# A change to a kernel

A Trainium2 kernel in Tile. Each change is traced through the code before it is run; then its result is given, and at the end why.

## The inputs

From the reference program:

~~~python
kernel_name = 'mk_xattn_ffn_d4_seqx_r4_b090d6'
~~~

The reference program's inputs, by name, type and shape:

~~~text
x: float32 [2, 1024, 256]
ctx_1024: float32 [2, 77, 256]
fside_Bx16xSxS2_0: float32 [2, 16, 1024, 77]
mask_Bx1xS2_ik0: int32 [2, 1, 77]
mask_Bx1xSxS2_bf0: bool [2, 1, 1024, 77]
L0_xattn_Wq: float32 [1024, 256]
L0_xattn_bq: float32 [1024]
L0_xattn_Wk: float32 [1024, 256]
L0_xattn_bk: float32 [1024]
L0_xattn_Wv: float32 [1024, 256]
L0_xattn_bv: float32 [1024]
L0_xattn_Wo: float32 [256, 1024]
L0_xattn_bo: float32 [256]
L0_ffn_W_in: float32 [256, 1024]
L0_ffn_b_in: float32 [1024]
L0_ffn_W_out: float32 [1024, 256]
L0_ffn_b_out: float32 [256]
L1_xattn_Wq: float32 [256, 256]
L1_xattn_Wk: float32 [256, 256]
L1_xattn_Wv: float32 [256, 256]
L1_xattn_Wo: float32 [256, 256]
L1_xattn_W1: float32 [1024, 256]
L1_xattn_b1: float32 [1024]
L1_xattn_W2: float32 [256, 1024]
L1_xattn_b2: float32 [256]
L1_xattn_g1: float32 [256]
L1_xattn_be1: float32 [256]
L1_xattn_g2: float32 [256]
L1_xattn_be2: float32 [256]
L1_ffn_ln1_g: float32 [256]
L1_ffn_ln1_b: float32 [256]
L1_ffn_w_qkv: float32 [256, 768]
L1_ffn_b_qkv: float32 [768]
L1_ffn_w_o: float32 [256, 256]
L1_ffn_b_o: float32 [256]
L1_ffn_ln2_g: float32 [256]
L1_ffn_ln2_b: float32 [256]
L1_ffn_gate_w: float32 [256, 8]
L1_ffn_gate_b: float32 [8]
L1_ffn_W1: float32 [8, 256, 1024]
L1_ffn_b1: float32 [8, 1024]
L1_ffn_W2: float32 [8, 1024, 256]
L1_ffn_b2: float32 [8, 256]
L2_ffn_Wg: float32 [256, 8]
L2_ffn_bg: float32 [8]
L2_ffn_W1: float32 [8, 256, 1024]
L2_ffn_b1: float32 [8, 1024]
L2_ffn_W2: float32 [8, 1024, 256]
L2_ffn_b2: float32 [8, 256]
L3_xattn_wq: float32 [256, 256]
L3_xattn_bq: float32 [256]
L3_xattn_wk: float32 [256, 256]
L3_xattn_bk: float32 [256]
L3_xattn_wv: float32 [256, 256]
L3_xattn_bv: float32 [256]
L3_xattn_wo: float32 [256, 256]
L3_xattn_bo: float32 [256]
L3_ffn_Wr: float32 [256, 8]
L3_ffn_br: float32 [8]
L3_ffn_W1: float32 [8, 256, 1024]
L3_ffn_W2: float32 [8, 1024, 256]
~~~

## The kernel

This version passes the check below. Parts that the changes do not touch are left out, as marked.

~~~python
from contextlib import ExitStack
import concourse.bass as bass
import concourse.tile as tile
from concourse import bass_isa, mybir
from concourse.masks import make_identity
from concourse._compat import with_exitstack
F32 = mybir.dt.float32
F32R = mybir.dt.float32r
I32 = mybir.dt.int32
U8 = mybir.dt.uint8
AF = mybir.ActivationFunctionType
ALU = mybir.AluOpType
AX = mybir.AxisListType
PSUM = bass.MemoryType.PSUM
P = 128
B, S, D = 2, 1024, 256
SK = 77
T = B * S
NT = T // P
NB = 4
TB = T // NB
NC = D // P
FF = 1024
NF = FF // P
E = 8
EPS = 1e-5
MAGIC = 12582912.0
@with_exitstack
def tile_layers(ctx: ExitStack, tc: tile.TileContext, a, out: bass.AP):
    nc = tc.nc
    const = ctx.enter_context(tc.tile_pool(name="const", bufs=1))
    resid = ctx.enter_context(tc.tile_pool(name="resid", bufs=1))
    rowp = ctx.enter_context(tc.tile_pool(name="rows", bufs=3))
    wbig = ctx.enter_context(tc.tile_pool(name="wbig", bufs=4))
    small = ctx.enter_context(tc.tile_pool(name="small", bufs=2))
    x_sb = resid.tile([P, NT, D], F32, name="x_sb")
    z_sb = resid.tile([P, NT, D], F32, name="z_sb")
    zT = resid.tile([P, 2, NC, T], F32R, name="zT")
    def big(name):
        w = wbig.tile([P, 2 * FF], F32, tag="wbig", name="w_" + name)
        w = w.rearrange("p (c f) -> p c f", f=a[name].shape[-1])
        nc.sync.dma_start(w, a[name].rearrange("(c p) f -> p c f", p=P))
        return w
    def big_expert(name, e):
        w = wbig.tile([P, 2 * FF], F32, tag="wbig", name=f"w_{name}_{e}")
        w = w.rearrange("p (c f) -> p c f", f=a[name].shape[-1])
        nc.sync.dma_start(w, a[name][e].rearrange("(c p) f -> p c f", p=P))
        return w
    def mid(name, pool, **kw):
        k, n = a[name].shape
        w = pool.tile([P, k // P, n], F32, name="w_" + name, **kw)
        nc.sync.dma_start(w, a[name].rearrange("(c p) f -> p c f", p=P))
        return w
    def column(name):
        shape = list(a[name].shape)
        t = const.tile(shape, F32, name="c_" + name)
        nc.scalar.dma_start(t, a[name])
        return t
    def row(name, dtype=F32):
        n = a[name].shape[-1]
        t = rowp.tile([P, n], dtype, tag=f"row{n}", name="r_" + name)
        nc.scalar.dma_start(t, a[name].partition_broadcast(P))
        return t
# ... lines 64 to 67 left out
    ctxT = const.tile([P, NC, B * SK], F32, name="ctxT")
# ... lines 69 to 71 left out
    ident = const.tile([P, P], F32, name="ident")
    make_identity(nc, ident)
    rank = const.tile([P, E], F32, name="rank")
# ... lines 75 to 77 left out
    def f32(ap):
        return ap.bitcast(F32)
    def split(hi, lo, src):
        nc.scalar.copy(hi, src)
        nc.vector.tensor_sub(lo, src, f32(hi))
    def split_biased(hi, lo, src, bias):
        nc.scalar.activation(hi, src, AF.Identity, bias=bias)
        nc.vector.scalar_tensor_tensor(lo, src, bias, f32(hi), ALU.add, ALU.subtract)
    def split_tile(pool, src, name, **kw):
        w = pool.tile([P, 2] + list(src.shape[1:]), F32R, name=name, tag=name, **kw)
        split(w[:, 0], w[:, 1], src)
        return w
    def mm3(ps, pairs):
        steps = [m for (lh, ll), (rh, rl) in pairs for m in ((lh, rh), (lh, rl), (ll, rh))]
        for n, (l, r) in enumerate(steps):
            nc.tensor.matmul(ps, l, r, start=(n == 0), stop=(n == len(steps) - 1))
    def parts(w, *idx):
        return tuple(w[(slice(None), p) + idx] for p in range(2))
    def zparts(c, cols):
        return parts(zT, c, cols)
    def stats(src, tiles):
        n = len(tiles)
        mv = small.tile([P, n, 2], F32, tag="mv", name="mv", bufs=4)
        for j, t in enumerate(tiles):
            st = small.tile([P, 6], F32, tag="st", name="st", bufs=4)
            nc.vector.bn_stats(st, src[:, t, :])
            nc.vector.bn_aggr(mv[:, j, :], st)
        v = small.tile([P, n], F32, tag="var", name="var", bufs=4)
        nc.vector.tensor_scalar(v, mv[:, :, 1], EPS, None, ALU.add)
        y = small.tile([P, n], F32, tag="rstd", name="rstd", bufs=4)
        u = small.tile([P, n], F32, tag="rstd_u", name="rstd_u", bufs=4)
# ... lines 109 to 115 left out
        return mv, y
    def normalise(dst, src, t, j, st):
        mv, rstd = st
        nc.vector.tensor_scalar(
            dst, src[:, t, :], mv[:, j, 0:1], rstd[:, j : j + 1], ALU.subtract, ALU.mult
        )
    def flip(psum, src, i, evac):
        for c in range(NC):
            ps = psum.tile([P, TB], F32, tag="mm", name="ps_t")
            for j in range(4):
                nc.tensor.transpose(
                    ps[:, j * P : (j + 1) * P], src[:, j, c * P : (c + 1) * P], ident
                )
            evac(zparts(c, slice(i * TB, (i + 1) * TB)), ps, c)
    def layernorm_T(src, keep=None, g=None, b=None):
        with tc.tile_pool(name="ps_ln", bufs=3, space=PSUM) as psum, tc.tile_pool(
            name="ln", bufs=2
        ) as tmp:
            for i in range(NB):
                st = stats(src, range(4 * i, 4 * i + 4))
                if keep is None:
                    zb = tmp.tile([P, 4, D], F32, tag="zb", name="zb")
                else:
                    zb = keep[:, 4 * i : 4 * i + 4, :]
                for j in range(4):
                    normalise(zb[:, j, :], src, 4 * i + j, j, st)
                def plain(dst, ps, c):
                    split(*dst, ps)
                def affine(dst, ps, c):
                    t = tmp.tile([P, TB], F32, tag="aff", name="aff")
                    nc.vector.tensor_scalar(
                        t, ps, g[:, c : c + 1], b[:, c : c + 1], ALU.mult, ALU.add
                    )
                    split(*dst, t)
                flip(psum, zb, i, plain if g is None else affine)
    def add_row(dst, r):
        for t in range(NT):
            nc.gpsimd.tensor_add(dst[:, t, :], dst[:, t, :], r)
    bout0 = row("L0_b_out")
    with tc.tile_pool(name="l0", bufs=1) as l0, tc.tile_pool(
        name="l0ps", bufs=2, space=PSUM
    ) as ps0, tc.tile_pool(name="l0pk", bufs=1, space=PSUM) as psk:
        kT = l0.tile([P, NF, B * SK], F32, name="kT0")
        vT = l0.tile([P, NF, B * SK], F32, name="vT0")
        for dst, w, bias in ((kT, WkT, bk0), (vT, WvT, bv0)):
            for f in range(NF):
                ps = psk.tile([P, 512], F32, tag="mm", name="ps_kv")
# ... lines 163 to 170 left out
                nc.vector.tensor_scalar(
                    dst[:, f, :], ps[:, : B * SK], bias[:, f : f + 1], None, ALU.add
                )
        G = l0.tile([P, 2, NC, B * SK], F32R, name="G0")
        for c in range(NC):
            ps = psk.tile([P, 512], F32, tag="mm", name="ps_g")
# ... lines 177 to 188 left out
        for b in range(B):
            keys = slice(b * SK, (b + 1) * SK)
            ps = psk.tile([P, 512], F32, tag="mm", name="ps_vo")
            for f in range(NF):
# ... lines 193 to 195 left out
            vo = l0.tile([P, D], F32, tag="vo", name="vo", bufs=2)
            nc.scalar.dma_start(vo[SK : SK + 1, :], a["L0_bo"])
            vraw = l0.tile([P, D], F32, tag="vraw", name="vraw", bufs=2)
            nc.scalar.copy(vraw[:SK], ps[:SK, :D])
            psb = psk.tile([P, 512], F32, tag="mm", name="ps_bq")
# ... lines 201 to 204 left out
            bqk = l0.tile([P, 1], F32, tag="bqk", name="bqk", bufs=2)
            nc.vector.tensor_copy(bqk[:SK], psb[:SK, :1])
            sc = ps0.tile([P, S], F32, tag="sc", name="sc0", bufs=1)
            for h in range(2):
                cols = slice(b * S + h * 512, b * S + (h + 1) * 512)
                mm3(
                    sc[:SK, h * 512 : (h + 1) * 512],
                    [(parts(G, c, keys), zparts(c, cols)) for c in range(NC)],
                )
            mx = l0.tile([P, 1], F32, tag="mx", name="mx0", bufs=2)
            nc.vector.tensor_reduce(mx[:SK], sc[:SK], AX.X, ALU.max)
            top = l0.tile([P, 1], F32, tag="top", name="top0", bufs=2)
            nc.vector.tensor_add(top[:SK], mx[:SK], bqk[:SK])
            nb = l0.tile([P, 1], F32, tag="nb", name="nb0", bufs=2)
            nc.vector.tensor_scalar(nb[:SK], bqk[:SK], top[:SK], scale, ALU.subtract, ALU.mult)
            pr = l0.tile([P, S], F32, tag="pr", name="pr0", bufs=2)
            nc.gpsimd.memset(pr[64:P], 1.0)
            sm = l0.tile([P, 1], F32, tag="sm", name="sm0", bufs=2)
            nc.scalar.activation(
                pr[:SK], sc[:SK], AF.Exp, bias=nb[:SK], scale=scale, accum_out=sm[:SK]
            )
            nc.vector.reciprocal(sm[:SK], sm[:SK])
            nc.vector.tensor_scalar(vo[:SK], vraw[:SK], sm[:SK], None, ALU.mult)
            for t in range(0, NT // B, 2):
                po = ps0.tile([P, 2, D], F32, tag="po", name="po0")
# ... lines 230 to 239 left out
    def scales(s, inv, amax, top):
        nc.vector.tensor_scalar(amax, amax, 1e-8, None, ALU.max)
        nc.vector.reciprocal(s, amax)
        nc.vector.tensor_scalar(s, s, top, None, ALU.mult)
        nc.vector.tensor_scalar(inv, amax, 1.0 / top, None, ALU.mult)
    def whole_amax(parts_):
        m = small.tile([P, 1], F32, tag="am1", name="am1")
        nc.vector.tensor_reduce(m, parts_, AX.X, ALU.max)
        r = small.tile([P, 1], F32, tag="am2", name="am2")
        nc.gpsimd.partition_all_reduce(r, m, P, bass_isa.ReduceOp.max)
        return r
    def round_to(dst, src, s):
        nc.vector.tensor_scalar(dst, src, s, MAGIC, ALU.mult, ALU.add)
        nc.vector.tensor_scalar(dst, dst, MAGIC, None, ALU.subtract)
    with tc.tile_pool(name="f0", bufs=1) as f0, tc.tile_pool(
        name="f0ps", bufs=6, space=PSUM
    ) as psf:
        wam = f0.tile([P, NF], F32, name="wam")
        nc.vector.tensor_reduce(wam, Win_fd, AX.X, ALU.max, apply_absolute_value=True)
        ws = f0.tile([P, NF], F32, name="ws")
        wi = f0.tile([P, NF], F32, name="wi")
# ... lines 261 to 263 left out
        Win = wbig.tile([P, NC, FF], F32R, tag="wbig", name="Win_q")
        for c in range(NC):
            for h in range(2):
                ps = psf.tile([P, 512], F32, tag="mm", name="ps_w")
# ... lines 268 to 274 left out
        oam = f0.tile([P, NF], F32, name="oam")
        nc.vector.tensor_reduce(oam, Wout, AX.X, ALU.max, apply_absolute_value=True)
        os_ = f0.tile([P, NF], F32, name="os")
        oi = f0.tile([P, NF], F32, name="oi")
        scales(os_, oi, oam, 127.0)
        Woq = wbig.tile([P, NF, D], F32R, tag="wbig", name="Wout_q")
# ... lines 281 to 284 left out
        zam = f0.tile([P, NT], F32, name="zam")
# ... lines 286 to 297 left out
        xs = f0.tile([P, 1], F32, name="xs")
        xi = f0.tile([P, 1], F32, name="xi")
        scales(xs, xi, am, 32767.0)
        def rounded(dst, ps, c):
            t = f0.tile([P, TB], F32, tag="zr", name="zr", bufs=3)
            round_to(t, ps, xs)
            split(*dst, t)
        for i in range(NB):
            flip(psf, z_sb[:, 4 * i : 4 * i + 4, :], i, rounded)
        hs = f0.tile([P, NF], F32, name="hs")
        nc.vector.tensor_scalar(hs, wi, xi, None, ALU.mult)
        add_row(x_sb, bout0)
        hT = f0.tile([P, NF, T], F32, name="hT0")
        ham = f0.tile([P, NF], F32, name="ham")
        for f in range(NF):
            for i in range(NB):
                ps = psf.tile([P, 512], F32, tag="mm", name="ps_h")
# ... lines 315 to 333 left out
        qs = f0.tile([P, 1], F32, name="qs")
        qi = f0.tile([P, 1], F32, name="qi")
        scales(qs, qi, am, 32767.0)
        for i in range(2 * NB):
# ... lines 338 to 340 left out
            hq = f0.tile([P, 2, NF, 256], F32R, tag="hq", name="hq", bufs=1)
# ... lines 342 to 346 left out
            for j in range(2):
                po = psf.tile([P, 512], F32, tag="mm", name="ps_o")
# ... lines 349 to 360 left out
    def context_attention(res, wq, wk, wv, wo, bq, bk, bv, score, scale=1.0):
        with tc.tile_pool(name="ca", bufs=1) as ca, tc.tile_pool(
            name="cw", bufs=3
        ) as cw, tc.tile_pool(name="ca_s", bufs=2, space=PSUM) as ps_s, tc.tile_pool(
            name="ca_t", bufs=1, space=PSUM
        ) as ps_t, tc.tile_pool(name="ca_m", bufs=2, space=PSUM) as ps_m:
            head_mask = ca.tile([P, 8], F32, name="head_mask")
            nc.sync.dma_start(head_mask, a["head_mask"])
            key_mask = ca.tile([P, 3, 4], F32, name="key_mask")
# ... lines 370 to 372 left out
            kD = ca.tile([P, 2, 2, B, 8, SK], F32R, name="kD")
            for s in range(2):
                ps = ps_m.tile([P, 512], F32, tag="mm", name="ps_k")
# ... lines 376 to 383 left out
                ks = ca.tile([P, 2, B * SK], F32R, tag="ks", name="ks", bufs=2)
# ... lines 385 to 397 left out
            vD = ca.tile([P, B, 3, 4, 4, 17], F32, name="vD")
            ctxR = ca.tile([P, NC, B, 4, SK], F32, name="ctxR")
            for j in range(4):
                nc.gpsimd.tensor_copy(
                    ctxR[:, :, :, j, :], ctxT.rearrange("p c (b k) -> p c b k", b=B)
                )
            for b in range(B):
                for ch in range(3):
                    n = min(P, 4 * SK - ch * P)
                    ps = ps_m.tile([P, 512], F32, tag="mm", name="ps_v")
# ... lines 408 to 415 left out
                    vb = ca.tile([P, D], F32, tag="vb", name="vb", bufs=2)
                    if bv is None:
                        nc.scalar.copy(vb[:n], ps[:n, :D])
                    else:
                        nc.vector.tensor_add(vb[:n], ps[:n, :D], bv[:n])
                    mask = key_mask[:n, ch]
# ... lines 422 to 428 left out
            for i in range(NB):
                b = i // (NB // B)
                qT = cw.tile([P, 2, 2, TB], F32R, tag="qT", name="qTc", bufs=2)
                for s in range(2):
                    ps = ps_m.tile([P, 512], F32, tag="mm", name="ps_q")
                    mm3(
                        ps,
                        [
                            (parts(wqs, c, slice(s * P, (s + 1) * P)), zparts(c, slice(i * TB, (i + 1) * TB)))
                            for c in range(NC)
                        ],
                    )
                    if bq is None:
                        split(qT[:, 0, s], qT[:, 1, s], ps)
                    else:
                        split_biased(qT[:, 0, s], qT[:, 1, s], ps, bq[:, s : s + 1])
                for jt in range(4):
                    t = 4 * i + jt
                    toks = slice(jt * P, (jt + 1) * P)
                    side = score(cw, t, None, None, None)
                    po = ps_m.tile([P, 4, 4, 17], F32, tag="mm", name="ps_av")
                    for s in range(2):
                        sp = ps_s.tile([P, 2, 512], F32, tag="s", name="ps_s")
# ... lines 452 to 457 left out
                        sc = cw.tile([P, 8, SK], F32, tag="sc", name="sc", bufs=5)
                        score(cw, t, s, (sp, sc), side)
                        mx = cw.tile([P, 8, 1], F32, tag="mx", name="mx", bufs=6)
                        nc.vector.tensor_reduce(mx[:, :, 0], sc, AX.X, ALU.max)
                        nc.gpsimd.tensor_sub(sc, sc, mx.to_broadcast([P, 8, SK]))
                        nc.scalar.activation(sc, sc, AF.Exp, scale=scale)
                        tp = ps_t.tile([P, 6, P], F32, tag="t", name="ps_pt")
                        pT = cw.tile([P, 6, P], F32, tag="pT", name="pT", bufs=3)
                        for g in range(2):
                            flat = sc[:, 4 * g : 4 * g + 4, :].rearrange("p j k -> p (j k)")
                            for ch in range(3):
                                n = min(P, 4 * SK - ch * P)
                                nc.tensor.transpose(
                                    tp[:n, 3 * g + ch, :], flat[:, ch * P : ch * P + n], ident
                                )
                        for g in range(2):
                            copy = nc.vector.tensor_copy if g else nc.scalar.copy
                            copy(pT[:, 3 * g : 3 * g + 2, :], tp[:, 3 * g : 3 * g + 2, :])
                        n = 4 * SK - 2 * P
# ... lines 477 to 487 left out
                    rs = cw.tile([P, 4, 4, 1], F32, tag="rs", name="rs")
                    nc.vector.reciprocal(rs, po[:, :, :, 16:17])
                    o = cw.tile([P, 4, 4, 16], F32, tag="o", name="oc")
                    nc.vector.tensor_mul(o, po[:, :, :, 0:16], rs.to_broadcast([P, 4, 4, 16]))
                    project_out(cw, ps_m, o.rearrange("p g j d -> p (g j d)"), wo_, res, t)
    def project_out(pool, psum, o, wo, res, t):
        tp = psum.tile([P, 512], F32, tag="mm", name="ps_ot")
        for c in range(NC):
            nc.tensor.transpose(tp[:, c * P : (c + 1) * P], o[:, c * P : (c + 1) * P], ident)
        oT = pool.tile([P, D], F32, tag="oT", name="oT", bufs=2)
        nc.scalar.copy(oT, tp[:, :D])
        ps = psum.tile([P, 512], F32, tag="mm", name="ps_wo")
        for c in range(NC):
            nc.tensor.matmul(
                ps[:, :D], oT[:, c * P : (c + 1) * P], wo[:, c, :], start=(c == 0), stop=(c == NC - 1)
            )
        nc.vector.tensor_add(res[:, t, :], ps[:, :D], res[:, t, :])
    FB = 256
    class Hidden:
        def __init__(self, pool, psum, act):
            self.pool, self.psum, self.act, self.last = pool, psum, act, None
        def block(self, i, w1, bias, w2, use):
            hT = self.pool.tile([P, 2, NF, FB], F32R, tag="hT", name="hT")
            for f in range(0, NF, 2):
                ps = self.psum.tile([P, 2, FB], F32, tag="h", name="ps_h")
                h = self.pool.tile([P, 2, FB], F32, tag="h", name="h32", bufs=2)
                for j in range(2):
                    mm3(
                        ps[:, j, :],
                        [
                            (parts(w1, c, slice((f + j) * P, (f + j + 1) * P)), zparts(c, slice(i * FB, (i + 1) * FB)))
                            for c in range(NC)
                        ],
                    )
                if bias is None:
                    nc.scalar.activation(h, ps, self.act)
                else:
                    for j in range(2):
                        nc.scalar.activation(h[:, j], ps[:, j], self.act, bias=bias[:, f + j : f + j + 1])
                nc.vector.tensor_copy(hT[:, 0, f : f + 2], h)
                nc.vector.tensor_sub(hT[:, 1, f : f + 2], h, f32(hT[:, 0, f : f + 2]))
            self.flush()
            self.last = (i, hT, w2, use)
        def flush(self):
            if self.last is None:
                return
            i, hT, w2, use = self.last
            self.last = None
            for j in range(2):
                po = self.psum.tile([P, 512], F32, tag="o", name="ps_o")
                mm3(
                    po[:, :D],
                    [(parts(hT, f, slice(j * P, (j + 1) * P)), parts(w2, f)) for f in range(NF)],
                )
                use(2 * i + j, po[:, :D])
    def experts(name, first, act, bias, ew, following=None, store=False):
        with tc.tile_pool(name="moe", bufs=2) as pool, tc.tile_pool(
            name="moeps", bufs=4, space=PSUM
        ) as psum:
            hid = Hidden(pool, psum, act)
            r1, r2 = first
            for e in range(E):
                w1, w2 = split_tile(pool, r1, "w1s"), split_tile(pool, r2, "w2s", bufs=1)
                if e + 1 < E:
                    r1, r2 = big_expert(name + "_W1", e + 1), big_expert(name + "_W2", e + 1)
                elif following is not None:
                    r1, r2 = big_expert(following + "_W1", 0), big_expert(following + "_W2", 0)
                def use(t, po, e=e):
                    nc.vector.scalar_tensor_tensor(
                        x_sb[:, t, :], po, ew[:, t, e : e + 1], x_sb[:, t, :], ALU.mult, ALU.add
                    )
                    if store and e == E - 1:
                        nc.sync.dma_start(out_dram[:, t, :], x_sb[:, t, :])
                for i in range(T // FB):
                    hid.block(i, w1, None if bias is None else bias[:, e, :], w2, use)
            hid.flush()
            return r1, r2
    def gate_logits(w, bias_row):
        lg = gtile("lg")
        with tc.tile_pool(name="gps", bufs=1, space=PSUM) as psum:
            ws = gates.tile([P, NC, 2, E], F32R, name="g_ws")
            split(ws[:, :, 0], ws[:, :, 1], w)
            ps = psum.tile([P, NT, 2, E], F32, name="ps_g")
# ... lines 571 to 582 left out
    def gtile(name, last=E):
        return gates.tile([P, NT, last], F32, tag=name, name="g_" + name)
    def wide(t):
        return t.to_broadcast([P, NT, E])
    def first_equal(values, to, name):
        sel, rk = gtile(name), gtile("rk", 1)
        nc.vector.tensor_tensor(sel, values, wide(to), ALU.is_equal)
        nc.vector.tensor_mul(sel, sel, rank.unsqueeze(1).to_broadcast([P, NT, E]))
        nc.vector.tensor_reduce(rk[:, :, 0], sel, AX.X, ALU.max)
        nc.vector.tensor_tensor(sel, sel, wide(rk), ALU.is_equal)
        return sel
    def row_max(values, name):
        mx = gtile(name, 1)
        nc.vector.tensor_reduce(mx[:, :, 0], values, AX.X, ALU.max)
        return mx
    def expert_bias(ew, b2):
        with tc.tile_pool(name="eb", bufs=1) as pool, tc.tile_pool(
            name="ebps", bufs=3, space=PSUM
        ) as psum:
            ewT = pool.tile([E, T], F32, name="ewT")
            for i in range(NB):
                ps = psum.tile([P, TB], F32, tag="mm", name="ps_ew")
# ... lines 605 to 607 left out
            for t in range(0, NT, 2):
                ps = psum.tile([P, 2, D], F32, tag="mm", name="ps_eb")
# ... lines 610 to 617 left out
    b1x = column("L1x_b1")
    layernorm_T(x_sb, keep=z_sb)
    add_row(x_sb, be2)
    def score_bias(pool, t, s, tiles, side):
        if s is None:
            fb = pool.tile([P, 16, SK], F32, tag="fb", name="fb", bufs=2)
            nc.gpsimd.dma_start(fb, a["fside"][t * P : (t + 1) * P])
            return fb
        sp, sc = tiles
# ... lines 627 to 636 left out
    context_attention(
        z_sb, "L1x_WqT", "L1x_WkT", "L1x_WvT", "L1x_WoT", None, None, None, score_bias
    )
    layernorm_T(z_sb, g=g1, b=be1)
    add_row(z_sb, b2x)
    with tc.tile_pool(name="f1", bufs=2) as pool, tc.tile_pool(
        name="f1ps", bufs=4, space=PSUM
    ) as psum:
        w1, w2 = split_tile(pool, W1x, "w1s"), split_tile(pool, W2x, "w2s")
        first = big_expert("L1f_W1", 0), big_expert("L1f_W2", 0)
        hid = Hidden(pool, psum, AF.Gelu)
        for i in range(T // FB):
            hid.block(
                i, w1, b1x, w2, lambda t, po: nc.vector.tensor_add(z_sb[:, t, :], po, z_sb[:, t, :])
            )
        hid.flush()
    for i in range(NB):
        st = stats(z_sb, range(4 * i, 4 * i + 4))
        for j in range(4):
            t = 4 * i + j
            normalise(z_sb[:, t, :], z_sb, t, j, st)
            nc.gpsimd.tensor_mul(z_sb[:, t, :], z_sb[:, t, :], g2)
            nc.vector.tensor_add(x_sb[:, t, :], x_sb[:, t, :], z_sb[:, t, :])
    ga, ba, gb, bb = (column(f"L1f_{n}") for n in ("ln1_g", "ln1_b", "ln2_g", "ln2_b"))
    bq1, bk1, b11 = column("L1f_bq"), column("L1f_bk"), column("L1f_b1")
# ... lines 662 to 664 left out
    for i in range(NB):
        st = stats(x_sb, range(4 * i, 4 * i + 4))
        for j in range(4):
            normalise(z_sb[:, 4 * i + j, :], x_sb, 4 * i + j, j, st)
    layernorm_T(z_sb, g=ga, b=ba)
    add_row(z_sb, bo1)
    with tc.tile_pool(name="sa", bufs=1) as sa, tc.tile_pool(
        name="sa_p", bufs=3
    ) as sp_, tc.tile_pool(name="sa_s", bufs=3, space=PSUM) as ps_s, tc.tile_pool(
        name="sa_o", bufs=1, space=PSUM
    ) as ps_o, tc.tile_pool(name="sa_m", bufs=1, space=PSUM) as ps_m:
        sel = sa.tile([P, 4, P], F32R, name="sel")
        sel_raw = wbig.tile([P, 4, P], F32, tag="wbig", name="sel_raw")
        nc.sync.dma_start(sel_raw, a["sel"])
        nc.scalar.copy(sel, sel_raw)
        ones_at = sa.tile([P, 2], F32, name="ones_at")
        nc.sync.dma_start(ones_at, a["ones_at"])
        wq1, wk1, wv1 = (
            split_tile(sa, mid(f"L1f_{n}", sp_, tag="pT", bufs=2), n + "s") for n in ("wq", "wk", "wv")
        )
        wo1 = mid("L1f_wo", sa)
        nm = sa.tile([P, 8, P], F32R, name="nm")
        nc.gpsimd.memset(f32(nm), 0.0)
        def rows_of(g):
            return slice(64 * g, 64 * g + 64)
        def values(b):
            vf = sa.tile([P, 8, 16 * 17 + 15], F32, tag="v", name="vs", bufs=2)
            nc.gpsimd.memset(vf, 1.0)
            v = vf[:, :, : 16 * 17].rearrange("p t (h d) -> p t h d", d=17)
            for t in range(8):
                ps = ps_m.tile([P, 512], F32, tag="mm", name="ps_v1")
                toks = slice(b * S + t * P, b * S + (t + 1) * P)
                mm3(ps[:, :D], [(zparts(c, toks), parts(wv1, c)) for c in range(NC)])
                nc.vector.tensor_add(
                    v[:, t, :, 0:16],
                    ps[:, :D].rearrange("p (h d) -> p h d", d=16),
                    bv1.rearrange("p (h d) -> p h d", d=16),
                )
            return vf
        def project_heads(b, s):
            qk = []
            for w, bias in ((wq1, bq1), (wk1, bk1)):
                d = wbig.tile([P, 2, S], F32R, tag="wbig", name="qk")
                for h in range(2):
                    ps = ps_m.tile([P, 512], F32, tag="mm", name="ps_qk")
                    cols = slice(b * S + h * 512, b * S + (h + 1) * 512)
                    mm3(
                        ps,
                        [(parts(w, c, slice(s * P, (s + 1) * P)), zparts(c, cols)) for c in range(NC)],
                    )
                    dh = slice(h * 512, (h + 1) * 512)
                    split_biased(d[:, 0, dh], d[:, 1, dh], ps, bias[:, s : s + 1])
                qk.append(d)
            return qk
        class Four:
            def __init__(self, b, s, qk, vf, o):
                self.s, self.vf, self.o, self.Q, self.K = s, vf, o, [], []
                for u in range(2):
                    rows = slice(64 * (s % 2) + 32 * u, 64 * (s % 2) + 32 * u + 32)
                    for w, src in enumerate(qk):
                        ps = ps_s.tile([P, 2, 512], F32, tag="s", name="ps_sel")
                        for h in range(2):
                            for p in range(2):
                                nc.tensor.matmul(
                                    ps[:, h, :],
                                    sel[rows, 2 * w + p, :],
                                    src[rows, p, h * 512 : (h + 1) * 512],
                                    start=(p == 0),
                                    stop=(p == 1),
                                )
                        d = sp_.tile([P, S], F32R, tag="qk"[w] + str(u), name="stack", bufs=2)
                        flat = ps.rearrange("p h n -> p (h n)")
                        if w == 0:
                            nc.scalar.copy(d, flat)
                        else:
                            nc.scalar.activation(d, flat, AF.Identity, bias=ones_at[:, u : u + 1])
                        (self.K if w else self.Q).append(d)
                self.m = sp_.tile([P, 8, 2, 2], F32, tag="m", name="m1")
            def maxima(self, t, u):
                pss = [ps_s.tile([P, 2, 512], F32, tag="s", name="ps_s1") for _ in range(2)]
                for h in range(2):
                    for g in range(2):
                        nc.tensor.matmul(
                            pss[g][:, h, :],
                            self.Q[u][rows_of(g), t * P : (t + 1) * P],
                            self.K[u][rows_of(g), h * 512 : (h + 1) * 512],
                            start=True,
                            stop=True,
                        )
                for g in range(2):
                    nc.vector.tensor_reduce(
                        self.m[:, t, g, u : u + 1], pss[g], AX.XY, ALU.max, negate=True
                    )
            def put_maxima(self):
                at = nm.rearrange("p t (g r) -> p t g r", g=2)[:, :, :, 48:52].rearrange(
                    "p t g (u two) -> p t g u two", two=2
                )
                nc.vector.tensor_copy(at[..., 0], self.m)
                nc.vector.tensor_sub(at[..., 1], self.m, f32(at[..., 0]))
                ps = ps_s.tile([P, 8, P], F32, tag="s", name="ps_nm")
                for t in range(8):
                    nc.tensor.transpose(ps[:, t, :], f32(nm[:, t, :]), ident)
                for u in range(2):
                    nc.vector.tensor_add(self.Q[u], ps.rearrange("p t n -> p (t n)"), f32(self.Q[u]))
            def weights(self, h, k):
                s = self.s
                if k == 0:
                    self.po = ps_o.tile([P, 512], F32, tag="o", name="ps_av1")
                po = self.po
                pT = sp_.tile([P, 4, 512], F32, tag="pT", name="pT1", bufs=2)
                for u in range(2):
                    ps = ps_s.tile([P, 2, 512], F32, tag="s", name="ps_s2")
                    for g in range(2):
                        nc.tensor.matmul(
                            ps[:, g, :],
                            self.K[u][rows_of(g), k * P : (k + 1) * P],
                            self.Q[u][rows_of(g), h * 512 : (h + 1) * 512],
                            start=True,
                            stop=True,
                        )
                    nc.scalar.activation(pT[:, 2 * u : 2 * u + 2, :], ps, AF.Exp, scale=0.25)
                for g in range(4):
                    at = 17 * (4 * s + g)
                    nc.tensor.matmul(
                        po[32 * g : 32 * g + 32, :],
                        self.vf[:, k, at : at + 32],
                        pT[:, g, :],
                        start=(k == 0),
                        stop=(k == 7),
                    )
                if k < 7:
                    return
                oT = sp_.tile([P, 512], F32, tag="oT1", name="oT1", bufs=1)
                nc.scalar.copy(oT, po)
                tp = ps_m.tile([P, 4, 4, 32], F32, tag="mm", name="ps_on")
                for j in range(4):
                    nc.tensor.transpose(
                        tp[:, j].rearrange("p g d -> p (g d)"), oT[:, j * P : (j + 1) * P], ident
                    )
                rs = sp_.tile([P, 4, 4, 1], F32, tag="rs", name="rs1")
                nc.vector.reciprocal(rs, tp[:, :, :, 16:17])
                nc.vector.tensor_mul(
                    self.o[:, 4 * h : 4 * h + 4, s * 64 : (s + 1) * 64].rearrange(
                        "p j (g d) -> p j g d", d=16
                    ),
                    tp[:, :, :, 0:16],
                    rs.to_broadcast([P, 4, 4, 16]),
                )
        now = None
        for n in range(4 * B + 1):
            nxt = None
            if n < 4 * B:
                b, s = n // 4, n % 4
                if s == 0:
                    vf = values(b)
                    o = sa.tile([P, 8, D], F32, tag="o", name="os1", bufs=1)
                if s % 2 == 0:
                    qk = project_heads(b, s // 2)
                nxt = Four(b, s, qk, vf, o)
            for i in range(16):
                if now is not None:
                    now.weights(i // 8, i % 8)
                if nxt is not None and i < 12:
                    for j in range(4 * i // 3, 4 * (i + 1) // 3):
                        nxt.maxima(j // 2, j % 2)
                    if i == 11:
                        nxt.put_maxima()
            if now is not None and n % 4 == 0:
                for t in range(8):
                    project_out(sp_, ps_m, now.o[:, t, :], wo1, z_sb, 2 * n - 8 + t)
            now = nxt
    layernorm_T(z_sb, g=gb, b=bb)
    for t in range(NT):
        nc.gpsimd.tensor_add(x_sb[:, t, :], x_sb[:, t, :], z_sb[:, t, :])
    with tc.tile_pool(name="gates", bufs=1) as gates:
        lg = gate_logits(gw1, gb1)
# ... lines 841 to 856 left out
        expert_bias(ew, b21)
        first = experts("L1f", first, AF.Relu, b11, ew, following="L2f")
    mask_i = row("mask_ik", I32)
    negk = const.tile([P, B * SK], F32, name="negk")
# ... lines 861 to 863 left out
    with tc.tile_pool(name="l2", bufs=3) as pool, tc.tile_pool(
        name="l2ps", bufs=2, space=PSUM
    ) as psum:
        ctx_sb = pool.tile([SK, B, D], F32, bufs=1, name="ctx_sb")
        nc.sync.dma_start(ctx_sb, a["ctx"].rearrange("b k d -> k b d"))
        ctxS = pool.tile([P, 2, NC, B * SK], F32R, bufs=1, name="ctxS")
        split(ctxS[:, 0], ctxS[:, 1], ctxT)
        for i in range(NB):
            b = i // (NB // B)
            keys = slice(b * SK, (b + 1) * SK)
            ps = psum.tile([P, 4, SK + 1], F32, tag="s", name="ps_s")
            at = 0 if b == 0 else b * SK - 1
            for j in range(4):
                t = 4 * i + j
                mm3(
                    ps[:, j, :],
                    [
                        (zparts(c, slice(t * P, (t + 1) * P)), parts(ctxS, c, slice(at, at + SK + 1)))
                        for c in range(NC)
                    ],
                )
            sc = pool.tile([P, 4, SK], F32, tag="sc", name="sc2")
            nc.vector.scalar_tensor_tensor(
                sc,
                ps[:, :, b * SK - at : (b + 1) * SK - at],
                1.0 / 16.0,
                negk[:, keys].unsqueeze(1).to_broadcast([P, 4, SK]), ALU.mult, ALU.add
            )
            mx = pool.tile([P, 4, 1], F32, tag="mx", name="mx2")
# ... lines 893 to 895 left out
            rs = pool.tile([P, 4], F32, tag="rs", name="rs2")
            nc.vector.tensor_reduce(rs, sc, AX.X, ALU.add)
            nc.vector.reciprocal(rs, rs)
            tp = psum.tile([P, 4, P], F32, tag="t", name="ps_t2")
            for j in range(4):
                nc.tensor.transpose(tp[:SK, j, :], sc[:, j, :], ident)
            pT = pool.tile([SK, 4, P], F32, tag="pT", name="pT2")
            nc.scalar.copy(pT, tp[:SK])
            for j in range(4):
                t = 4 * i + j
                po = psum.tile([P, 512], F32, tag="o", name="ps_o2")
# ... lines 907 to 913 left out
    with tc.tile_pool(name="gates", bufs=1) as gates:
# ... lines 915 to 919 left out
        expert_bias(ew, b22)
        first = experts("L2f", first, AF.Relu, b12, ew, following="L3f")
    bq3, bk3 = column("L3x_bq"), column("L3x_bk")
    bv3, bo3 = row("L3x_bv"), row("L3x_bo")
    layernorm_T(x_sb)
    add_row(x_sb, bo3)
    neg_c = const.tile([P, 1], F32, name="neg_c")
    nc.vector.memset(neg_c, -4e9)
    def score_masked(pool, t, s, tiles, side):
        if s is None:
            mb = pool.tile([P, SK], U8, tag="mb", name="mb")
            nc.gpsimd.dma_start(mb, a["mask_bf"][t * P : (t + 1) * P])
            return mb
        sp, sc = tiles
        nc.scalar.copy(sc.rearrange("p (g h) k -> p g (h k)", g=2), sp[:, :, : 4 * SK])
        nc.vector.copy_predicated(
            sc,
            side.unsqueeze(1).to_broadcast([P, 8, SK]),
            neg_c.unsqueeze(1).to_broadcast([P, 8, SK]),
        )
# ... lines 940 to 944 left out
    with tc.tile_pool(name="gates", bufs=1) as gates:
# ... lines 946 to 954 left out
        nc.vector.tensor_mul(ew, s1, wide(m1))
        experts("L3f", first, AF.Gelu, None, ew, store=True)
def _constants():
    import numpy as np
    sel = np.zeros((4, 2, 16, 4, 2, 64), np.float32)
    for w, places in enumerate(((0, 32), (16,), (0, 16), (32,))):
        for at in places:
            for g in range(2):
                for d in range(16):
                    sel[:, g, d, w, g, at + d] = 1
    ones_at = np.zeros((2, 64, 2), np.float32)
    for u in range(2):
        ones_at[:, 48 + 2 * u : 50 + 2 * u, u] = 1
    head_mask = np.zeros((P, 8), np.float32)
    head_mask[np.arange(P), np.arange(P) // 16] = 1
    key_mask = np.zeros((3 * P, 4), np.float32)
    key_mask[np.arange(4 * SK), np.arange(4 * SK) // SK] = 1
    return {
        "sel": sel.reshape(P, 4, P),
        "ones_at": ones_at.reshape(P, 2),
        "head_mask": head_mask,
        "key_mask": key_mask.reshape(3, P, 4).transpose(1, 0, 2),
    }
def _layout(i):
    import numpy as np
    i = {k: np.asarray(v) for k, v in i.items()}
    def part(v):
        return v.reshape(-1, P).T
    def line(v):
        return v.reshape(1, -1)
    def chunks(w):
        return w.reshape(2, P, -1).transpose(1, 0, 2)
    def per_expert(v):
        return v.reshape(E, NF, P).transpose(2, 0, 1)
    qkv, bqkv = i["L1_ffn_w_qkv"], i["L1_ffn_b_qkv"]
    r = {
        "x": i["x"].reshape(T, D),
        "ctx": i["ctx_1024"],
        "ctxT": i["ctx_1024"].reshape(B * SK, D).T,
        "fside": i["fside_Bx16xSxS2_0"].transpose(0, 2, 1, 3).reshape(T, 16, SK),
        "mask_ik": line(i["mask_Bx1xS2_ik0"]),
        "mask_bf": i["mask_Bx1xSxS2_bf0"].reshape(T, SK),
        "L0_Wq": i["L0_xattn_Wq"],
        "L0_WkT": i["L0_xattn_Wk"].T,
# ... lines 999 to 1033 left out
        "L1f_gate_b": line(i["L1_ffn_gate_b"]),
        "L1f_W1": i["L1_ffn_W1"],
        "L1f_b1": per_expert(i["L1_ffn_b1"]),
        "L1f_W2": i["L1_ffn_W2"],
        "L1f_b2": i["L1_ffn_b2"],
        "L2f_Wg": chunks(i["L2_ffn_Wg"]),
# ... lines 1040 to 1057 left out
    r.update(_constants())
    return {k: np.ascontiguousarray(v) for k, v in r.items()}
def kernel(**inputs):
    import concourse.bacc as bacc
# ... lines 1062 to 1064 left out
    for name, v in _layout(inputs).items():
        arrays[f"in_{name}"] = v
        args[name] = nc.dram_tensor(
            f"in_{name}", v.shape, mybir.dt.from_np(v.dtype), kind="ExternalInput"
        ).ap()
    out = nc.dram_tensor("out_x", (T, D), F32, kind="ExternalOutput").ap()
    with tile.TileContext(nc) as tc:
        tile_layers(tc, args, out)
    r = run(nc, [arrays], core_ids=[0])
    return r.results[0]["out_x"].reshape(B, S, D)
~~~

## The check

Each version is built for the chip and then run in the instruction-level simulator with its race detector on. The run must end, and the outputs must be finite and agree with the reference within bounds. A version can fail by a data race, a semaphore race, a deadlock, NaN or inf, wrong values, a read of memory that it has not written, or a refusal by the build. The simulator fills memory that was never written with NaN and refuses most reads of bytes that still belong to an earlier tile. Tile gives a tile its slot at its first write; tiles of one tag take their slots in the order in which the code first writes them, while other ready work may be reordered; a deadlock over slots is found when the kernel is built.

## Change 1, to the kernel above

~~~diff
--- before.py
+++ after.py
@@ -31,7 +31,7 @@
     const = ctx.enter_context(tc.tile_pool(name="const", bufs=1))
     resid = ctx.enter_context(tc.tile_pool(name="resid", bufs=1))
     rowp = ctx.enter_context(tc.tile_pool(name="rows", bufs=3))
-    wbig = ctx.enter_context(tc.tile_pool(name="wbig", bufs=4))
+    wbig = ctx.enter_context(tc.tile_pool(name="wbig", bufs=3))
     small = ctx.enter_context(tc.tile_pool(name="small", bufs=2))
     x_sb = resid.tile([P, NT, D], F32, name="x_sb")
     z_sb = resid.tile([P, NT, D], F32, name="z_sb")
@@ -643,7 +643,6 @@
         name="f1ps", bufs=4, space=PSUM
     ) as psum:
         w1, w2 = split_tile(pool, W1x, "w1s"), split_tile(pool, W2x, "w2s")
-        first = big_expert("L1f_W1", 0), big_expert("L1f_W2", 0)
         hid = Hidden(pool, psum, AF.Gelu)
         for i in range(T // FB):
             hid.block(
@@ -673,23 +672,22 @@
     ) as sp_, tc.tile_pool(name="sa_s", bufs=3, space=PSUM) as ps_s, tc.tile_pool(
         name="sa_o", bufs=1, space=PSUM
     ) as ps_o, tc.tile_pool(name="sa_m", bufs=1, space=PSUM) as ps_m:
-        sel = sa.tile([P, 4, P], F32R, name="sel")
-        sel_raw = wbig.tile([P, 4, P], F32, tag="wbig", name="sel_raw")
+        sel = sa.tile([P, 6, P], F32R, name="sel")
+        sel_raw = wbig.tile([P, 6, P], F32, tag="wbig", name="sel_raw")
         nc.sync.dma_start(sel_raw, a["sel"])
         nc.scalar.copy(sel, sel_raw)
-        ones_at = sa.tile([P, 2], F32, name="ones_at")
+        ones_at = sa.tile([P, 4], F32, name="ones_at")
         nc.sync.dma_start(ones_at, a["ones_at"])
         wq1, wk1, wv1 = (
             split_tile(sa, mid(f"L1f_{n}", sp_, tag="pT", bufs=2), n + "s") for n in ("wq", "wk", "wv")
         )
         wo1 = mid("L1f_wo", sa)
+        vf = sa.tile([P, 8, 16 * 17 + 15], F32, name="vs")
+        nc.gpsimd.memset(vf, 1.0)
+        o = sa.tile([P, 8, D], F32, name="os1")
         nm = sa.tile([P, 8, P], F32R, name="nm")
         nc.gpsimd.memset(f32(nm), 0.0)
-        def rows_of(g):
-            return slice(64 * g, 64 * g + 64)
         def values(b):
-            vf = sa.tile([P, 8, 16 * 17 + 15], F32, tag="v", name="vs", bufs=2)
-            nc.gpsimd.memset(vf, 1.0)
             v = vf[:, :, : 16 * 17].rearrange("p t (h d) -> p t h d", d=17)
             for t in range(8):
                 ps = ps_m.tile([P, 512], F32, tag="mm", name="ps_v1")
@@ -700,7 +698,6 @@
                     ps[:, :D].rearrange("p (h d) -> p h d", d=16),
                     bv1.rearrange("p (h d) -> p h d", d=16),
                 )
-            return vf
         def project_heads(b, s):
             qk = []
             for w, bias in ((wq1, bq1), (wk1, bk1)):
@@ -717,11 +714,12 @@
                 qk.append(d)
             return qk
         class Four:
-            def __init__(self, b, s, qk, vf, o):
-                self.s, self.vf, self.o, self.Q, self.K = s, vf, o, [], []
+            def __init__(self, b, s, qk):
+                self.s, self.Q, self.K = s, [], []
                 for u in range(2):
                     rows = slice(64 * (s % 2) + 32 * u, 64 * (s % 2) + 32 * u + 32)
-                    for w, src in enumerate(qk):
+                    ks = []
+                    for w, src in ((0, qk[0]), (1, qk[1]), (2, qk[1])):
                         ps = ps_s.tile([P, 2, 512], F32, tag="s", name="ps_sel")
                         for h in range(2):
                             for p in range(2):
@@ -732,13 +730,16 @@
                                     start=(p == 0),
                                     stop=(p == 1),
                                 )
-                        d = sp_.tile([P, S], F32R, tag="qk"[w] + str(u), name="stack", bufs=2)
+                        d = sp_.tile([P, S], F32R, tag="qkk"[w] + f"{w}{u}", name="stack", bufs=2)
                         flat = ps.rearrange("p h n -> p (h n)")
                         if w == 0:
                             nc.scalar.copy(d, flat)
+                            self.Q.append(d)
                         else:
-                            nc.scalar.activation(d, flat, AF.Identity, bias=ones_at[:, u : u + 1])
-                        (self.K if w else self.Q).append(d)
+                            at = 2 * u + w - 1
+                            nc.scalar.activation(d, flat, AF.Identity, bias=ones_at[:, at : at + 1])
+                            ks.append(d)
+                    self.K.append(ks)
                 self.m = sp_.tile([P, 8, 2, 2], F32, tag="m", name="m1")
             def maxima(self, t, u):
                 pss = [ps_s.tile([P, 2, 512], F32, tag="s", name="ps_s1") for _ in range(2)]
@@ -746,8 +747,8 @@
                     for g in range(2):
                         nc.tensor.matmul(
                             pss[g][:, h, :],
-                            self.Q[u][rows_of(g), t * P : (t + 1) * P],
-                            self.K[u][rows_of(g), h * 512 : (h + 1) * 512],
+                            self.Q[u][:, t * P : (t + 1) * P],
+                            self.K[u][g][:, h * 512 : (h + 1) * 512],
                             start=True,
                             stop=True,
                         )
@@ -777,8 +778,8 @@
                     for g in range(2):
                         nc.tensor.matmul(
                             ps[:, g, :],
-                            self.K[u][rows_of(g), k * P : (k + 1) * P],
-                            self.Q[u][rows_of(g), h * 512 : (h + 1) * 512],
+                            self.K[u][g][:, k * P : (k + 1) * P],
+                            self.Q[u][:, h * 512 : (h + 1) * 512],
                             start=True,
                             stop=True,
                         )
@@ -787,7 +788,7 @@
                     at = 17 * (4 * s + g)
                     nc.tensor.matmul(
                         po[32 * g : 32 * g + 32, :],
-                        self.vf[:, k, at : at + 32],
+                        vf[:, k, at : at + 32],
                         pT[:, g, :],
                         start=(k == 0),
                         stop=(k == 7),
@@ -804,7 +805,7 @@
                 rs = sp_.tile([P, 4, 4, 1], F32, tag="rs", name="rs1")
                 nc.vector.reciprocal(rs, tp[:, :, :, 16:17])
                 nc.vector.tensor_mul(
-                    self.o[:, 4 * h : 4 * h + 4, s * 64 : (s + 1) * 64].rearrange(
+                    o[:, 4 * h : 4 * h + 4, s * 64 : (s + 1) * 64].rearrange(
                         "p j (g d) -> p j g d", d=16
                     ),
                     tp[:, :, :, 0:16],
@@ -815,12 +816,9 @@
             nxt = None
             if n < 4 * B:
                 b, s = n // 4, n % 4
-                if s == 0:
-                    vf = values(b)
-                    o = sa.tile([P, 8, D], F32, tag="o", name="os1", bufs=1)
                 if s % 2 == 0:
                     qk = project_heads(b, s // 2)
-                nxt = Four(b, s, qk, vf, o)
+                nxt = Four(b, s, qk)
             for i in range(16):
                 if now is not None:
                     now.weights(i // 8, i % 8)
@@ -831,8 +829,11 @@
                         nxt.put_maxima()
             if now is not None and n % 4 == 0:
                 for t in range(8):
-                    project_out(sp_, ps_m, now.o[:, t, :], wo1, z_sb, 2 * n - 8 + t)
+                    project_out(sp_, ps_m, o[:, t, :], wo1, z_sb, 2 * n - 8 + t)
+            if n % 4 == 0 and nxt is not None:
+                values(n // 4)
             now = nxt
+    first = big_expert("L1f_W1", 0), big_expert("L1f_W2", 0)
     layernorm_T(z_sb, g=gb, b=bb)
     for t in range(NT):
         nc.gpsimd.tensor_add(x_sb[:, t, :], x_sb[:, t, :], z_sb[:, t, :])
@@ -956,22 +957,23 @@
         experts("L3f", first, AF.Gelu, None, ew, store=True)
 def _constants():
     import numpy as np
-    sel = np.zeros((4, 2, 16, 4, 2, 64), np.float32)
-    for w, places in enumerate(((0, 32), (16,), (0, 16), (32,))):
+    sel = np.zeros((4, 2, 16, 6, 2, 64), np.float32)
+    for w, places in enumerate(((0, 32), (16,), (0, 16), (32,), (0, 16), (32,))):
         for at in places:
-            for g in range(2):
+            for g in {0, 1} if w < 2 else {w // 2 - 1}:
                 for d in range(16):
                     sel[:, g, d, w, g, at + d] = 1
-    ones_at = np.zeros((2, 64, 2), np.float32)
+    ones_at = np.zeros((2, 64, 2, 2), np.float32)
     for u in range(2):
-        ones_at[:, 48 + 2 * u : 50 + 2 * u, u] = 1
+        for g in range(2):
+            ones_at[g, 48 + 2 * u : 50 + 2 * u, u, g] = 1
     head_mask = np.zeros((P, 8), np.float32)
     head_mask[np.arange(P), np.arange(P) // 16] = 1
     key_mask = np.zeros((3 * P, 4), np.float32)
     key_mask[np.arange(4 * SK), np.arange(4 * SK) // SK] = 1
     return {
-        "sel": sel.reshape(P, 4, P),
-        "ones_at": ones_at.reshape(P, 2),
+        "sel": sel.reshape(P, 6, P),
+        "ones_at": ones_at.reshape(P, 4),
         "head_mask": head_mask,
         "key_mask": key_mask.reshape(3, P, 4).transpose(1, 0, 2),
     }
~~~

### Trace

1. The hunks in order.
 - `wbig` goes from `bufs=4` to `bufs=3`. Each slot is 2*1024*4 = 8192 bytes per partition.
 - The early `first = big_expert("L1f_W1", 0), ...` leaves the `f1` block.
 - `sel` and `sel_raw` become `[P, 6, P]` and `ones_at` becomes `[P, 4]`.
 - `vf` and `o` become single tiles made once, `rows_of` goes, and `values` returns nothing.
 - `Four` builds two K stacks per u, with tags `q00`, `q01`, `k10`, `k11`, `k20`, `k21`.
 - `maxima` and `weights` contract over all 128 rows.
 - `values(n // 4)` moves to the end of the trip, and `first` is loaded after the attention block.
 - `_constants` builds the wider `sel` and `ones_at`.

2. `_constants`, shapes. `sel` is (4,2,16,6,2,64), so 4*2*16 = 128 rows, 6 planes and 2*64 = 128 columns. `reshape(P, 6, P)` fits the new tile. `ones_at` is (2,64,2,2), which reshapes to (128,4), equal to the tile. `sel_raw` needs 6*128*4 = 3072 bytes, inside an 8192-byte slot. The DMA shapes match.

3. `_constants`, values. The expression `{0, 1} if w < 2 else {w // 2 - 1}` gives planes 0 and 1 both groups, planes 2 and 3 group 0, and planes 4 and 5 group 1. In `Four`, `sel[rows, 2 * w + p, :]` uses planes 0,1 for w=0, planes 2,3 for w=1 and planes 4,5 for w=2. Plane pair (0,32)/(16) places Q hi at 0 and 32 and Q lo at 16. Pair (0,16)/(32) places K hi at 0 and 16 and K lo at 32. Products are hi*hi, lo*hi and hi*lo. K stack w=1 has zeros in rows 64-127 and stack w=2 has zeros in rows 0-63.

4. Does the full contraction mix the two groups? Old code took rows 64g..64g+63 of Q and K. New code takes all 128 rows of Q against `self.K[u][g]`. For g=0 the rows 64-127 of K are 0 from the matmul and get a bias from `ones_at[:, at : at + 1]`, with at = 2u + w - 1 = 2u + g. Column (u=0,g=0) is 1 only at rows 48,49 of group 0; column (1,1) is 1 only at rows 64+50 and 64+51. The other group's rows therefore remain exactly 0. Q there holds selected values and added maxima, all finite, so it contributes 0 and never NaN.

5. `put_maxima` writes `nm` columns 48:52 in both groups, (u two) ordered, so u=0 owns 48,49 and u=1 owns 50,51. `Q[u]` receives all four in each group, but K has ones only at 48+2u and 49+2u of its own group. The negated maximum for (g,u) arrives as hi plus residue. During `maxima` Q rows 48-51 are still zero, since planes 0 and 1 put nothing there, so the maxima are of raw scores.

6. Operand legality. Both matmul operands now start at partition 0 with K=128, and outputs are 512 fp32 columns, one bank each. The selection matmuls keep 32-row slices starting at 0, 32, 64 or 96. The third selection is the same form. The F32R stack is written by an `activation`, as the former K stack was. PSUM: `ps_s` is 3 tiles of two banks, `ps_o` 1, `ps_m` 1, total 8, unchanged.

7. Stack slots. Each `Four` writes each of the six tags once, and each tag has 2 buffers. At n=0 slot 0 is taken, at n=1 slot 1, at n=2 slot 0 again. Trip 2 builds Four(2) after trip 1 ran all `weights` of Four(0), the last readers of slot 0. At n=7 Four(7) needs the slot of Four(5), whose weights ran in trip 6. No circle is formed. `m` still has sp_'s 3 buffers.

8. Who writes `vf` before its first read? The memset of 1.0 fills all 287 columns. At n=0, `now` is None, and `values(0)` runs at the end. Trip n=1 runs `weights` of Four(0), reading `vf[:, k, at : at + 32]`, with maximum at = 17*15 = 255 and end 287, inside the tile. Columns 16 of each 17 keep 1.0 since `values` writes only 0:16, so the denominator survives reuse.

9. Is `vf` overwritten too early? At n=4, `now` is Four(3) of batch 0; its 16 `weights` calls precede `values(1)` in the code. Trips 5 to 8 read batch 1. At n=8 `nxt` is None, so no `values(2)` with tokens past T. The matmul reads against the vector writes are a WAR on one tile, and the dependency tracking orders it. `values(1)` reads `zT`, which `project_out` does not touch; it writes `z_sb`.

10. `o`: s=0..3 fill columns 64s..64s+63 for both h, all before the project loop at n=4 (tokens 2*4-8+t = 0..7) and n=8 (8..15). Trip 5 writes `o` again only after those transposes by tracked WAR. `vf` and `o` are resolved as closures of `tile_layers`, and nothing in `weights` assigns them.

11. `wbig` with 3 slots, attention. `sel_raw` takes one and is freed after its copy. Trip 0: q and k. Trip 2: the third slot and one released; the old pair's last readers are the selections of Four(1), earlier in the code. The same holds at 4 and 6. `first` then takes two slots after the last pair's readers. With the former early load, two slots would be held across this region; that load is gone, and `experts("L1f", first, ...)` still receives the pair.

12. `wbig`, experts. `split_tile` copies r1 and r2 before the next pair is requested, so the first new tile takes the third slot and the second takes a slot released by a split. The split of r1 needs a free `w1s` of two, that of r2 the single `w2s`. With `bufs=1`, w2s of expert e+1 waits on the last flush of expert e. That flush is called from `self.flush()` inside the next `hid.block(0, ...)`, after `split_tile` in the code. Does this circle? The w2s release depends on the flush reads, which depend on hT and the old w2s, and not on any wbig load of the new expert. The new expert's w1 is already split from a loaded r1. No slot of `wbig` is needed by the flush.

13. `wbig`, layer 0. `Win_fd`, `Wout`, `Win_q` occupy three; `Wout_q` needs one back. `Win_fd` is last used, as far as the printed names show, in making `Win_q`, before `Woq`. Where W1x, W2x and the layer 0 weights are loaded is left out, as are the weight loads in `context_attention` while the `following` pair is held; these are not guessed at.

14. SBUF in the `sa` phase: stacks +4*4096 = +16384; `sel` +1024; `ones_at` 8 to 16 bytes, within its padding; `vf` from two to one, -9184; `wbig` -8192. The sum is +32 bytes. The base total cannot be formed, but this growth is tiny. Other phases lose 8192 bytes.

15. Weighing. The riskiest new access is the reuse of the single `vf`, closed by `values(n // 4)` standing after the weights loop together with WAR tracking. The zero blocks of K close the wider contraction. What remains is an unseen early `wbig` user that would need a fourth slot, which would be a deadlock at build, and a 32-byte growth. The forecast is a pass.

Verdict before the run: it passes the check (chance of passing: 85 in 100).

### Result

The version passed the check.

## Why change 1 passed

A near version deadlocked:

~~~text
DeadlockException: Deadlock detected!
Tile vs_6516 (needed by I-6517, InstMemset from kernel.py::690) is waiting for a slot of tag 'v' of pool 'sa' (bufs=1); all of that tag's slots are held by vs_4947.
Tile ps_qk_5043 (needed by I-5044, InstMatmult from kernel.py::93) is waiting for a slot of tag 'mm' of pool 'sa_m' (bufs=1); all of that tag's slots are held by ps_qk_5034.
Tile qk_5033 (needed by I-5041, InstActivation from kernel.py::84) is waiting for a slot of tag 'wbig' of pool 'wbig' (bufs=3); all of that tag's slots are held by qk_5014, w_L1f_W1_0_3373, w_L1f_W2_0_3375.
[cut]
~~~

From that version to this one (the hunks that bear on the fault; 4 others are left out):

~~~diff
--- before.py
+++ after.py
@@ -644,5 +644,4 @@
     ) as psum:
         w1, w2 = split_tile(pool, W1x, "w1s"), split_tile(pool, W2x, "w2s")
-        first = big_expert("L1f_W1", 0), big_expert("L1f_W2", 0)
         hid = Hidden(pool, psum, AF.Gelu)
         for i in range(T // FB):
@@ -684,9 +683,10 @@
         )
         wo1 = mid("L1f_wo", sa)
+        vf = sa.tile([P, 8, 16 * 17 + 15], F32, name="vs")
+        nc.gpsimd.memset(vf, 1.0)
+        o = sa.tile([P, 8, D], F32, name="os1")
         nm = sa.tile([P, 8, P], F32R, name="nm")
         nc.gpsimd.memset(f32(nm), 0.0)
         def values(b):
-            vf = sa.tile([P, 8, 16 * 17 + 15], F32, tag="v", name="vs", bufs=1)
-            nc.gpsimd.memset(vf, 1.0)
             v = vf[:, :, : 16 * 17].rearrange("p t (h d) -> p t h d", d=17)
             for t in range(8):
@@ -818,10 +817,7 @@
             if n < 4 * B:
                 b, s = n // 4, n % 4
-                if s == 0:
-                    vf = values(b)
-                    o = sa.tile([P, 8, D], F32, tag="o", name="os1", bufs=1)
                 if s % 2 == 0:
                     qk = project_heads(b, s // 2)
-                nxt = Four(b, s, qk, vf, o)
+                nxt = Four(b, s, qk)
             for i in range(16):
                 if now is not None:
@@ -834,6 +830,9 @@
             if now is not None and n % 4 == 0:
                 for t in range(8):
-                    project_out(sp_, ps_m, now.o[:, t, :], wo1, z_sb, 2 * n - 8 + t)
+                    project_out(sp_, ps_m, o[:, t, :], wo1, z_sb, 2 * n - 8 + t)
+            if n % 4 == 0 and nxt is not None:
+                values(n // 4)
             now = nxt
+    first = big_expert("L1f_W1", 0), big_expert("L1f_W2", 0)
     layernorm_T(z_sb, g=gb, b=bb)
     for t in range(NT):
~~~

The riskiest place is slot order in the attention block with three `wbig` slots. In trip 0 `sel_raw` gives back its slot after `nc.scalar.copy(sel, sel_raw)`, and the Q and K projections need two slots at once. They find them because `first = big_expert(...)` now stands after the loop.

In the near version that load stood in the `f1` block and its tiles are read only in `experts`. The message shows `qk_5014` and both `w_L1f` tiles holding all three slots, with `qk_5033` waiting. The first Q cannot be released: the u=1 selection reads it, but its `ps_sel` is first written after the u=0 K selections, which need the missing K. `ps_qk_5043` then waits behind the unevacuated `ps_qk_5034`.

The message also lists `vs_6516` behind `vs_4947`. There `values(b)` opened the next `vf` ahead of the `weights` calls of `Four(3)`, which still read the old one. By tracing, that likely closes a second circle through tags `mm` and `s`; alone it was not run. The single `vf` and the late `values(n // 4)` remove it.

The rule, from the task's statement of Tile: tiles of one tag are first written in code order. The original kernel was protected by `bufs=4` for `wbig` and `bufs=2` for `v`.

On a chip. No chip run of this version is shown, and a pass in the simulator leaves that open.

The trace in hindsight. The forecast was right. Step 11 decided it: it counts the slots and says that with the early load "two slots would be held across this region", which is what the near run met. Steps 8 and 9 place `values(n // 4)` after the last batch readers. Step 4 closes the wider contraction through the zero K rows, and step 14's 16384 + 1024 - 9184 - 8192 = 32 recounts. Step 13 rests on left-out lines for the layer 0 weights, and step 15 kept that doubt about a fourth slot; the pass settles both, along with the space.

To carry over. When a change cuts a shared pool's `bufs`, count the tiles held across each later block, prefetched weights included, and where a single-buffered tile is reopened ahead of its old readers, check that this closes no circle.
